# A change to a kernel

A Trainium2 kernel in raw Bass. Each change is traced through the code before it is run; then its result is given, and at the end why.

## The inputs

From the reference program:

~~~python
kernel_name = 'mk_cond_seq_d2_seqx_r2_87fb6e'
~~~

The reference program's inputs, by name, type and shape:

~~~text
x: float32 [8, 512, 512]
cond_2048: float32 [8, 1024]
mask_BxSx1_fk1: float32 [8, 512, 1]
mask_BxS_ik0: int32 [8, 512]
L0_cond_ln_w: float32 [512]
L0_cond_ln_b: float32 [512]
L0_cond_Wq: float32 [512, 512]
L0_cond_bq: float32 [512]
L0_cond_Wk: float32 [512, 512]
L0_cond_bk: float32 [512]
L0_cond_Wv: float32 [512, 512]
L0_cond_bv: float32 [512]
L0_cond_W_emb: float32 [1024, 1024]
L0_cond_b_emb: float32 [1024]
L0_cond_ln2_w: float32 [512]
L0_cond_ln2_b: float32 [512]
L0_cond_W_out: float32 [512, 512]
L0_cond_b_out: float32 [512]
L1_cond_norm_scale: float32 [512]
L1_cond_norm_bias: float32 [512]
L1_cond_Wq: float32 [512, 512]
L1_cond_bq: float32 [512]
L1_cond_Wk: float32 [512, 512]
L1_cond_bk: float32 [512]
L1_cond_Wv: float32 [512, 512]
L1_cond_bv: float32 [512]
L1_cond_film_emb_W: float32 [1024, 1024]
L1_cond_film_emb_b: float32 [1024]
L1_cond_film_norm_scale: float32 [512]
L1_cond_film_norm_bias: float32 [512]
L1_cond_film_out_W: float32 [512, 512]
L1_cond_film_out_b: float32 [512]
~~~

## The kernel

This version passes the check below. Parts that the changes do not touch are left out, as marked.

~~~python
from contextlib import ExitStack
import concourse.bass as bass
from concourse import mybir
P = 128
LAYERS = 2
B, S, D, E = 8, 512, 512, 1024
T = S // P
C = D // P
KE = E // P
UNITS = LAYERS * B
LAST = UNITS - 1
HEADS = (8, 16)
# ... lines 13 to 38 left out
def layer_of(u):
    return u // B
def tiles_of(name, unit, which=range(4)):
# ... lines 42 to 70 left out
        for before in reversed(PLACES[:here]):
# ... lines 72 to 76 left out
def build(nc, x_d, emb_d, mask0_d, mask1_d, w_d, bias_d, wemb_d, cols_d, ident_d, blocks_d, out_d):
    with ExitStack() as ctx:
# ... lines 79 to 263 left out
        x0_hi_ready, x0_lo_ready, xt_hi_ready, xt_lo_ready = sem("x0_hi_ready"), sem("x0_lo_ready"), sem("xt_hi_ready"), sem("xt_lo_ready")
        y_stats_ready, y_mv_ready, y_var_ready, y_rstd_ready = (
            sem("y_stats_ready"), sem("y_mv_ready"), sem("y_var_ready"), sem("y_rstd_ready"))
        y_scaled, z_ready, tanh_ready, h_ready = sem("y_scaled"), sem("z_ready"), sem("tanh_ready"), sem("h_ready")
        h_hi_ready, h_lo_ready, ht_hi_ready, ht_lo_ready = sem("h_hi_ready"), sem("h_lo_ready"), sem("ht_hi_ready"), sem("ht_lo_ready")
# ... lines 269 to 271 left out
        q0_ready, o0_ready = sem("q0_ready"), sem("o0_ready")
# ... lines 273 to 279 left out
        def freed_by(stage, unit):
            if stage == "V":
                return v_lo_ready if layer_of(unit) else v_biased
# ... lines 283 to 287 left out
        def _(sp):
            def load_mask(u):
# ... lines 290 to 293 left out
                sp.dma_start(mask_add[:, u % 2, :], mask_d[layer_of(u), u % B:u % B + 1, :].broadcast_to([P, S])).then_inc(mask_loaded, 16)
# ... lines 295 to 313 left out
                src = x_d[u] if u < B else out_d[u - B]
                sp.dma_start(xu(u), src.rearrange("(t p) d -> p t d", p=P)).then_inc(x_loaded[u % XR], 16)
            def load_rows(u):
                layer = layer_of(u)
                sp.wait_ge(film_stored, 64 * (layer + 1))
                sp.dma_start(rows_now[:], film_d[layer, u % B:u % B + 1].broadcast_to([P, 2, D])).then_inc(rows_loaded, 16)
            def store_table(layer):
                sp.wait_ge(film_ready, layer + 1)
                for c in range(C):
                    rows = film_part[c].start
                    out = film_d[layer].rearrange("b n (j c e) -> c b n j e", j=2, c=C)[c]
                    sp.dma_start(out, film[rows:rows + B].rearrange("b n (j e) -> b n j e", j=2)).then_inc(film_stored, 16)
            def turn(out, source, ready, value, turned):
                sp.wait_ge(ready, value)
                sp.sem_inc(turn_allowed, 1)
                sp.dma_start_transpose(out, source).then_inc(turned, 16)
            def blocks_of(out):
                return out.rearrange("p (n m) -> p n m", m=P)
            def turn_h(u):
                if u == 1:
                    sp.wait_ge(v_lo_ready, 4)
                else:
                    sp.wait_ge(done["O"], 4 * (u - 1))
                sp.wait_ge(h_lo_ready, 4 * u)
                turn(ht_hi.rearrange("p t c m -> p (t c) m"), flat_h[0], h_hi_ready, 4 * u, ht_hi_ready)
                turn(ht_lo.rearrange("p t c m -> p (t c) m"), flat_h[1], h_lo_ready, 4 * u, ht_lo_ready)
            def turn_k(u):
                if u == 0:
                    sp.wait_ge(q0_ready, 1)
                turn(blocks_of(kt_hi), kq_hi[:], k_hi_ready, 4 * (u + 1), kt_hi_ready)
                turn(blocks_of(kt_lo), k_lo, k_lo_ready, 4 * (u + 1), kt_lo_ready)
            def turn_x(u, j):
                sp.wait_ge(done["V" if u in Q_FIRST else "Q"], 4 * u + 2 * j + 2)
                if (u, j) == (0, 1):
                    sp.wait_ge(xt_hi_ready, 16)
                    sp.wait_ge(xt_lo_ready, 16)
                for out, source, ready, turned in ((xt_hi, flat_x[0], xp_hi_ready, xt_hi_ready), (xt_lo, flat_x[1], xp_lo_ready, xt_lo_ready)):
                    turn(out[:, 2 * j:2 * j + 2].rearrange("p t c m -> p (t c) m"), source[:, 2 * j * D:2 * (j + 1) * D],
                         ready, 4 * u + 2 * j + 2, turned)
            def turn_q(u):
                sp.wait_ge(kt_hi_ready, 16 * (u + 1))
                sp.wait_ge(kt_lo_ready, 16 * (u + 1))
                if u == LAST:
                    half = 2 * D
                    turn(blocks_of(qt_hi)[:, 0:8], kq_hi[:, 0:half], q_hi_ready, 4 * u + 2, qt_hi_ready)
                    turn(blocks_of(qt_lo)[:, 0:8], q_lo[:, 0:half], q_lo_ready, 4 * u + 2, qt_lo_ready)
                    turn(blocks_of(qt_hi)[:, 8:16], kq_hi[:, half:2 * half], q_hi_ready, 4 * u + 4, late_qt_hi)
                    turn(blocks_of(qt_lo)[:, 8:16], q_lo[:, half:2 * half], q_lo_ready, 4 * u + 4, late_qt_lo)
                    return
                turn(blocks_of(qt_hi), kq_hi[:], q_hi_ready, 4 * (u + 1), qt_hi_ready)
                turn(blocks_of(qt_lo), q_lo, q_lo_ready, 4 * (u + 1), qt_lo_ready)
            def first_step():
                load_x(2)
                load_mask(1)
                turn_k(0)
                turn_x(0, 0)
                turn_q(0)
                turn_x(0, 1)
            def step(u):
                if u == 1:
                    store_table(0)
                    load_x(3)
                    sp.dma_start(v_column[:], bias_d[1][0].rearrange("(c p) -> p c", p=P), allow_slow_non_contiguous=True).then_inc(v_column_loaded, 16)
                    for dst, src in zip((bias_q[1], bias_o[1]), bias_d[1][1:]):
                        load_row(dst[:], src, row_bias_loaded[1])
                elif u < LAST - 1:
                    sp.wait_ge(out_stored, 16 * (u - 1))
                    load_x(u + 2)
                if u == 4:
                    store_table(1)
                if u < LAST:
                    load_mask(u + 1)
                if u == PREP - 1:
                    sp.wait_ge(o0_ready, 1)
                    load_w(1, K_)
                elif u == PREP:
                    sp.wait_ge(film_half, 4)
                    load_w(1, V_)
                elif u == PREP + 2:
                    sp.wait_ge(w_ready[1], 1)
                    load_w(1, Q_)
# ... lines 395 to 402 stand in the diff
                load_rows(u)
                if u < LAST:
                    turn_x(u, 0)
                turn_q(u)
                if u < LAST:
                    turn_x(u, 1)
                    sp.wait_ge(x_new, 4 * u)
                    sp.dma_start(out_d[(u - 1) % B].rearrange("(t p) d -> p t d", p=P), xu(u - 1)).then_inc(out_stored, 16)
            for t in range(T):
                sp.dma_start(xt(0, t), x_d[0, t * P:t * P + P, :]).then_inc(x0_loaded[t], 16)
            load_w(0, K_)
            load_w(0, Q_)
            sp.dma_start(mask_add[:, 0, :], mask0_d[0:1, :].broadcast_to([P, S])).then_inc(mask0_loaded, 16)
            load_w(0, V_)
            sp.dma_start(blocks[:], blocks_d).then_inc(blocks_loaded, 16)
            load_x(1)
            load_row(bias_v[:], bias_d[0][0], v_bias_loaded)
            for dst, src in zip((bias_q[0], bias_o[0]), bias_d[0][1:]):
                load_row(dst[:], src, row_bias_loaded[0])
            load_film_w(0, 0)
            load_film_w(0, 1)
            sp.wait_ge(w_ready[0], 4)
            sp.wait_ge(shift_part, 1)
            load_w(0, O_)
            first_step()
            for u in range(1, UNITS):
                step(u)
            for unit, tiles, new, count in ((LAST - 1, (0, 1), x_new, 4 * LAST - 2), (LAST - 1, (2, 3), x_added, 2), (LAST, (0,), x_added, 3),
                                            (LAST, (1,), x_added, 4), (LAST, (2,), x_new, 4 * LAST - 1), (LAST, (3,), x_new, 4 * LAST)):
# ... lines 432 to 436 left out
        def _(pe):
# ... lines 438 to 473 left out
                        nc.tensor.matmul(outs[i], hi[:, c, i * P:i * P + P], xt_lo[:, :, c, :], start=False, stop=False)
                for i in range(C):
                    for c in range(C):
                        if i == 0:
                            pe.wait_ge(w_ready[0], c + 1)
                        last = nc.tensor.matmul(outs[i], lo[:, c, i * P:i * P + P], xt_hi[:, :, c, :], start=False, stop=(c == C - 1))
                    last.then_inc(done["K"], 1)
                    if i == 1:
                        shift_sums(0, K_)
                shift_sums(0, Q_)
                shift_parts(0, V_)
                sum_w(0, V_)
            def project_keys(u, tiles=range(C), between=lambda i: None):
                hi, lo = w_hi[layer_of(u)][K_], w_lo[layer_of(u)][K_]
                for i in tiles:
                    f = slice(i * P, i * P + P)
                    out = take_bank("K", i, u).rearrange("p (t m) -> p t m", t=T)
                    product(out, split_pairs(lambda c: hi[:, c, f], lambda c: lo[:, c, f],
                                             lambda c: xt_hi[:, :, c, :], lambda c: xt_lo[:, :, c, :])).then_inc(done["K"], 1)
                    between(i)
            def keys_of_first_half(u, i):
                hi, lo = w_hi[layer_of(u)][K_], w_lo[layer_of(u)][K_]
                out = take_bank("K", i, u).rearrange("p (t m) -> p t m", t=T)
                pe.wait_ge(xt_hi_ready, 32 * u - 16)
                pe.wait_ge(xt_lo_ready, 32 * u - 16)
                f = slice(i * P, i * P + P)
                for c in range(C):
                    for n, (w, xs) in enumerate(((hi, xt_hi), (hi, xt_lo), (lo, xt_hi))):
                        nc.tensor.matmul(out[:, 0:2, :], w[:, c, f], xs[:, 0:2, c, :], start=(c == n == 0), stop=False)
# ... lines 503 to 510 stand in the diff
                    f = slice(i * P, i * P + P)
                    for c in range(C):
                        for w in (hi, lo):
                            nc.tensor.matmul(outs[i][:, 2:4, :], w[:, c, f], xt_hi[:, 2:4, c, :], start=False, stop=False)
                pe.wait_ge(xt_lo_ready, 32 * u)
                for i in range(2):
                    f = slice(i * P, i * P + P)
                    for c in range(C):
                        last = nc.tensor.matmul(outs[i][:, 2:4, :], hi[:, c, f], xt_lo[:, 2:4, c, :], start=False, stop=(c == C - 1))
                    last.then_inc(done["K"], 1)
            def project_tokens(name, unit, m, a_hi, a_lo, tiles=range(T), between=lambda i: None, at=()):
                hi, lo = w_hi[layer_of(unit)][m], w_lo[layer_of(unit)][m]
                for i in tiles:
                    out = take_bank(name, i, unit)
                    product(out, split_pairs(lambda c: a_hi[:, i, c, :], lambda c: a_lo[:, i, c, :],
                                             lambda c: hi[:, c, :], lambda c: lo[:, c, :]), at).then_inc(done[name], 1)
                    between(i)
            def output(unit, tiles=range(T), between=lambda i: None, at=()):
                project_tokens("O", unit, O_, ht_hi, ht_lo, tiles, between, at)
            def ln2_in_rows():
                pe.wait_ge(cols_loaded, 16)
                for layer in range(LAYERS):
                    for n, at in enumerate((LN2_W, LN2_B)):
                        for c in range(C):
                            column = cols[:, layer, at + c:at + c + 1].broadcast_to([P, 32])
                            out = ring[5][film_part[c], (2 * layer + n) * P:(2 * layer + n) * P + P]
                            last = nc.tensor.matmul(out, column, ident[:], start=True, stop=True)
                last.then_inc(ln2_turned, 1)
            def film_product(layer, half):
                if layer:
                    pe.wait_ge(h_ready, 8)
# ... lines 542 to 601 left out
            def attention(u):
                pe.wait_ge(kt_hi_ready, 16 * (u + 1))
                pe.wait_ge(kt_lo_ready, 16 * (u + 1))
                pe.wait_ge(v_lo_ready, 4 * (u + 1))
                if u:
                    pe.wait_ge(att_ready, att_count(u - 1))
                for c in range(C):
                    f = slice(c * P, c * P + P)
                    k_parts = (lambda t: tile(kt_hi, c, t), lambda t: tile(kt_lo, c, t))
                    v_parts_t = (lambda t: v_hi[:, t, f], lambda t: v_lo[:, t, f])
                    left, right = (k_parts, v_parts_t) if layer_of(u) == 0 else (v_parts_t, k_parts)
                    last = pairs_of_heads(c, split_pairs(*left, *right))
                last.then_inc(att_summed, 1)
# ... lines 615 to 632 left out
            def attend(u):
                pe.wait_ge(qt_hi_ready, 16 * (u + 1))
                if u not in Q_FIRST:
                    pe.wait_ge(att_lo_ready, att_count(u))
                for pair in ((0, 1), (2, 3)):
                    take_bank("Y", pair[0], u)
                    if u == LAST and pair[0] == 2:
                        pe.wait_ge(late_qt_hi, 16)
                    if u == 0 and pair[0] == 2:
                        pe.wait_ge(first_rows_ready, C)
                    for t in pair:
                        for c in range(C):
                            if u in Q_FIRST and t == 0:
                                pe.wait_ge(att_lo_ready, (att_count(u - 1) if u else 0) + c + 1)
                            for n, part in enumerate((att_hi, att_lo)):
                                for j in range(2):
                                    g = slice(j * HALF, j * HALF + HALF)
                                    nc.tensor.matmul(y_at(t)[:, j, c * HALF:c * HALF + HALF], tile(qt_hi, t, c)[g, :], part[g, c, g],
                                                     start=(t % 2 == c == n == 0), stop=False)
                    if pair[0] == 0:
                        pe.wait_ge(qt_lo_ready, 16 * (u + 1))
                    elif u == LAST:
                        pe.wait_ge(late_qt_lo, 16)
                    for t in pair:
                        for c in range(C):
                            for j in range(2):
                                g = slice(j * HALF, j * HALF + HALF)
                                last = nc.tensor.matmul(y_at(t)[:, j, c * HALF:c * HALF + HALF], tile(qt_lo, t, c)[g, :], att_hi[g, c, g],
                                                        start=False, stop=(t == pair[1] and c == C - 1))
                        last.then_inc(done["Y"], 1)
            def first_unit():
# ... lines 664 to 675 left out
                keys_of_first_half(1, 0)
                keys_of_first_half(1, 1)
                first_attention()
                first_rows()
                sum_w(0, O_)
                attend(0)
            def step(u):
                shifted = PREPARED[1][u - PREP] if PREP <= u < PREP + 3 else None
                def with_q(i):
                    if u == 2 and i < 2:
                        film_product(1, i)
                    if shifted is not None and i == 0:
                        pe.wait_ge(h_ready, 4 * u)
                        shift_parts(1, shifted)
                    elif shifted is not None and i == 2:
                        shift_sums(1, shifted)
                def with_o(i):
                    if u == 2 and i == 3:
                        bound_film(1)
                    if PREP <= u < PREP + 4 and i == 3:
                        sum_w(1, PREPARED[1][u - PREP])
                if u == B:
                    pe.wait_ge(w_ready[1], 1)
                keys_by_halves(u)
                project_keys(u, (2, 3))
                if u == B:
                    pe.wait_ge(w_ready[1], 2)
                project_tokens("V", u, V_, xt_hi, xt_lo)
                if u == B:
                    pe.wait_ge(w_ready[1], 3)
# ... lines 706 to 715 stand in the diff
                pe.wait_ge(ht_lo_ready, 16 * u)
                output(u - 1, between=with_o)
                attend(u)
            def last_unit(u):
                keys_by_halves(u)
                project_keys(u, (2, 3))
                project_tokens("Q", u, Q_, xt_hi, xt_lo)
                project_tokens("V", u, V_, xt_hi, xt_lo)
                pe.wait_ge(ht_hi_ready, 16 * u)
                pe.wait_ge(ht_lo_ready, 16 * u)
                output(u - 1, (0,))
                pe.wait_ge(h_ready, 4 * u)
                attention(u)
                output(u - 1, (1,))
                attend(u)
                output(u - 1, (2,))
                output(u - 1, (3,), at=((4, lambda: turn_h(0)),))
            def turn_h(t):
                out = (att_ps[:].rearrange("p c n -> p (c n)"), film_ps[:])[t % 2]
                if t < 2:
                    pe.wait_ge(att_ready, att_count(LAST))
                    pe.wait_ge(h_ready, 4 * LAST)
                else:
                    pe.wait_ge(h_lo_ready, 4 * LAST + t - 1)
                pe.wait_ge(h_ready, 4 * LAST + t + 1)
                for c in range(C):
                    last = nc.tensor.transpose(out[:, c * P:c * P + P], kt_or_y[:, t, c * P:c * P + P], ident[:])
                last.then_inc(h_turned, 1)
            def last_output(t, at=()):
                pe.wait_ge(h_hi_ready, 4 * LAST + t + 1)
                pe.wait_ge(h_lo_ready, 4 * LAST + t + 1)
                output(LAST, (t,), at=at)
# ... lines 748 to 766 left out
            last_output(0, ((6, lambda: turn_h(1)),))
            last_output(1, ((7, lambda: turn_h(2)),))
            last_output(2, ((7, lambda: turn_h(3)),))
            last_output(3)
        @block.vector
        def _(dve):
# ... lines 773 to 915 left out
            def masked_keys(u, i):
# ... lines 917 to 921 left out
                nc.vector.tensor_tensor_reduce(k_or_qt[:, i, :], bank("K", i, u), mask_add[:, u % 2, :], scale_down[:, layer_of(u), K_:K_ + 1],
                                               -3.4e38, ALU.add, ALU.max, k_max[:, i:i + 1]).then_inc(k_masked, 1)
            def key_shift(u):
                bias_k = cols[:, layer_of(u), B_K:B_K + C]
# ... lines 926 to 941 left out
            def values(u, t):
                layer = layer_of(u)
# ... lines 944 to 958 left out
            def by_head(a, u):
                return a.rearrange("p (h e) -> p h e", h=HEADS[layer_of(u)])
            def wide(a, u):
                heads = HEADS[layer_of(u)]
                return a[:, 0:heads].unsqueeze(2).broadcast_to([P, heads, D // heads])
            def queries(u, t):
                layer, heads = layer_of(u), HEADS[layer_of(u)]
# ... lines 966 to 973 left out
            def mask_attention(u):
                layer = layer_of(u)
# ... lines 976 to 990 left out
            def query_sums(u, tiles=range(T)):
                layer, heads = layer_of(u), HEADS[layer_of(u)]
# ... lines 993 to 995 left out
            def query_recip(u):
                layer, heads = layer_of(u), HEADS[layer_of(u)]
# ... lines 998 to 1006 left out
            def residual(unit, t):
                layer = layer_of(unit)
                dve.wait_ge(x_biased, 4 * (unit + 1))
                dve.wait_ge(done["O"], 4 * unit + t + 1)
                nc.vector.scalar_tensor_tensor(out=xt(unit, t), in0=bank("O", t, unit), scalar=down_o[:, layer:layer + 1],
                                               in1=xt(unit, t), op0=ALU.mult, op1=ALU.add).then_inc(x_new, 1)
            def attended(u, t):
                half = HEADS[layer_of(u)] // 2
# ... lines 1015 to 1043 left out
            def gate(unit, t):
                assert unit != LAST
                dve.wait_ge(tanh_ready, 4 * unit + t + 1)
                nc.vector.scalar_tensor_tensor(out=y_of(unit)[:, t, :], in0=tanh_at(unit, t), scalar=1.0, in1=y_of(unit)[:, t, :],
                                               op0=ALU.add, op1=ALU.mult).then_inc(h_ready, 1)
# ... lines 1049 to 1059 left out
            def keys_beside_h(u):
# ... lines 1061 to 1067 left out
                gate(u - 1, 0)
# ... lines 1069 to 1071 left out
                gate(u - 1, 1)
                for i in range(C):
                    low_keys(u, i)
                gate(u - 1, 2)
                gate(u - 1, 3)
# ... lines 1077 to 1100 left out
                    low_keys(0, i)
                fold(0, V_)
                queries(0, 1)
                queries(0, 2)
                values(0, 0)
                queries(0, 3)
                values(0, 1)
                rows_of_film(0)
                find_film_peak(0)
                values(0, 2)
                find_peak(0, O_)
                values(0, 3)
                film_scales(0)
                last_value_low()
                dve.wait_ge(blocks_loaded, 16)
                mask_attention(0)
                query_sums(0)
                query_recip(0)
                def scales_of_output():
                    find_scale(0, O_)
                    output_scale(0)
                attended_all(0, scales_of_output)
            def second_keys_beside_h():
                masked_keys(1, 0)
                masked_keys(1, 1)
                affine(0, 0)
                masked_keys(1, 2)
                masked_keys(1, 3)
                key_shift(1)
                for t in range(1, T):
# ... lines 1131 to 1143 stand in the diff
                    second_keys_beside_h()
                else:
                    keys_beside_h(u)
                for t in range(2 if u == 1 else 0, T):
                    values(u, t)
                for t in range(T):
# ... lines 1150 to 1159 stand in the diff
                        find_film_peak(1)
                    elif prepares is not None and t == 1:
                        find_peak(1, prepares)
                if prepares is not None:
                    find_scale(1, prepares)
                attended_all(u)
                if prepares == O_:
                    output_scale(1)
                    v_scales(1)
                if u == 2:
                    film_scales(1)
            def last_unit(u):
                keys_beside_h(u)
                for t in range(T):
                    queries(u, t)
                values(u, 2)
                values(u, 3)
                query_sums(u)
                mask_attention(u)
                query_recip(u)
                residual(u - 1, 0)
                residual(u - 1, 1)
                down = scale_down[:, 1, FILM:FILM + 1]
                link(nc.vector.tensor_scalar(z_down[:], down, 2.0, None, ALU.mult))
                link(nc.vector.tensor_scalar(h_up[:], scale_up[:, 1, FILM:FILM + 1], 1.0, None, ALU.mult))
                nc.vector.memset(spare[:, 6:7], 0.0).then_inc(h_up_ready, 1)
            def last_h_low(t):
                dve.wait_ge(h_hi_ready, 4 * LAST + t + 1)
                nc.vector.scalar_tensor_tensor(out=ht_lo[:, t], in0=turned_h(t), scalar=h_up[:], in1=ht_hi[:, t], op0=ALU.mult,
                                               op1=ALU.subtract).then_inc(h_lo_ready, 1)
            def tail():
# ... lines 1191 to 1199 left out
                residual(LAST, 2)
                residual(LAST, 3)
# ... lines 1202 to 1230 left out
        def _(act):
# ... lines 1232 to 1281 left out
            def normalise(unit):
                act.wait_ge(x_affine_ready, unit + 2)
                if unit > 1:
                    act.wait_ge(q_lo_ready, 4 * (unit - 1))
                    act.wait_ge(q_summed, 4 * (unit - 1))
                    act.wait_ge(xt_hi_ready, 32 * (unit - 1))
# ... lines 1288 to 1297 left out
            def exponent_of_keys(u, i):
                act.wait_ge(k_shift_ready, u + 1)
                nc.scalar.activation(k_or_qt[:, i, :], k_or_qt[:, i, :], ACT.Exp, bias=k_shift[:, i:i + 1],
                                     accum_out=k_sum[:, i:i + 1]).then_inc(k_exp, 1)
            def high_keys(u):
                act.wait_ge(k_recip_ready, u + 1)
                if u:
                    act.wait_ge(qt_hi_ready, 16 * u)
                for i in range(C):
                    nc.scalar.activation(kq_hi[:, i * S:i * S + S], k_or_qt[:, i, :], ACT.Copy, scale=k_recip[:, i:i + 1]
                                         ).then_inc(k_hi_ready, 1)
            def tanh_of(unit, t):
                layer = layer_of(unit)
                act.wait_ge(z_ready, 4 * unit + t + 1)
                if t >= 2:
                    act.wait_ge(h_ready, 4 * unit + t - 1)
                elif t == 0:
                    act.wait_ge(att_ready, att_count(unit))
                elif unit == 0 or PREP <= unit < PREP + 4:
                    act.wait_ge(w_scale_ready, 4 + (unit - PREP + 1 if unit else 0))
                elif unit == 2:
                    act.wait_ge(film_ready, 2)
                nc.scalar.activation(tanh_at(unit, t), y_of(unit)[:, t, :], ACT.Tanh, scale=scale_down[:, layer, FILM:FILM + 1]
                                     ).then_inc(tanh_ready, 1)
            def last_silu(t):
# ... lines 1323 to 1325 left out
                nc.scalar.activation(kt_or_y[:, t, :], kt_or_y[:, t, :], ACT.Silu, scale=z_down[:]).then_inc(h_ready, 1)
            def high_h(unit, t):
                act.wait_ge(h_ready, 4 * unit + t + 1)
                if t == 0 and unit:
                    act.wait_ge(ht_hi_ready, 16 * unit)
                elif t == 0:
                    act.wait_ge(x_squared, 8)
                nc.scalar.copy(hp_hi[:, t, :], y_of(unit)[:, t, :]).then_inc(h_hi_ready, 1)
            def high_values(u, tiles):
                layer = layer_of(u)
                if u > 1:
                    act.wait_ge(x_squared, 4 * min(u + 1, LAST))
                if u == LAST:
                    act.wait_ge(xt_hi_ready, 32 * LAST)
                    act.wait_ge(xt_lo_ready, 32 * LAST)
                for t in tiles:
                    if u == LAST and t < 2:
                        act.wait_ge(done["V"], 4 * u + t + 1)
                        nc.scalar.activation(v_of(u)[:, t, :], bank("V", t, u), ACT.Copy, scale=scale_down[:, layer, V_:V_ + 1]
                                             ).then_inc(v_full, 1)
                        act.wait_ge(v_full, t + 1)
                        nc.scalar.copy(v_hi[:, t, :], v_of(u)[:, t, :]).then_inc(v_hi_ready, 1)
                    elif layer:
                        act.wait_ge(done["V"], 4 * u + t + 1)
                        nc.scalar.activation(v_hi[:, t, :], bank("V", t, u), ACT.Copy, scale=scale_down[:, layer, V_:V_ + 1]
                                             ).then_inc(v_hi_ready, 1)
                    else:
                        v = v_of(u)[:, t, :]
                        act.wait_ge(v_biased, 4 * u + t + 1)
                        nc.scalar.activation(v, v, ACT.Copy, scale=mask_cols[:, u * T + t:u * T + t + 1]).then_inc(v_masked, 1)
                        act.wait_ge(v_masked, 4 * u + t + 1 - (u > 0))
                        nc.scalar.copy(v_hi[:, t, :], v).then_inc(v_hi_ready, 1)
            def last_value_high():
                act.wait_ge(v_biased, T)
                nc.scalar.activation(v_hi[:, T - 1, :], v_of(0)[:, T - 1, :], ACT.Copy, scale=mask_cols[:, T - 1:T]).then_inc(v_hi_ready, 1)
            def exponent_of_queries(u, t):
                act.wait_ge(q_centred, 4 * u + t + 1)
                if layer_of(u):
                    act.wait_ge(xp_lo_ready, 4 * min(u + 1, LAST))
                elif u:
                    act.wait_ge(v_lo_ready, 4 * u + t + 1)
                nc.scalar.activation(q[:, t, :], bank("Q", t, u), ACT.Exp, bias=ln_one[:]).then_inc(q_exp, 1)
            def halve_queries(u, t):
                if t == 0:
                    act.wait_ge(kt_hi_ready, 16 * (u + 1))
                    act.wait_ge(k_lo_ready, 4 * (u + 1))
                act.wait_ge(q_exp, 4 * u + t + 1)
                nc.scalar.copy(kq_hi[:, t * D:t * D + D], q[:, t, :]).then_inc(q_hi_ready, 1)
            def high_queries(u, t):
                exponent_of_queries(u, t)
                halve_queries(u, t)
            def high_attention(u):
                if u in Q_FIRST:
                    for c in range(C):
                        act.wait_ge(att_ready, (att_count(u - 1) if u else 0) + c + 1)
                        nc.scalar.copy(att_hi[:, c, :], att[:, c, :]).then_inc(att_hi_ready, 1)
# ... lines 1382 to 1387 stand in the diff
                    exponent_of_keys(u, i)
                tanh_of(u - 1, 1)
                high_keys(u)
                high_h(u - 1, 0)
# ... lines 1392 to 1399 stand in the diff
                act.wait_ge(first_rows_spread, 1)
                out = rows_now[:].rearrange("p n (j c e) -> p n j c e", j=2, c=C)
                for c in range(C):
                    at = c % 2 * 2 * P
                    nc.scalar.copy(out[:, :, :, c, :], ring[4 + c // 2][:, at:at + 2 * P].rearrange("p (n j e) -> p n j e", n=2, j=2)
                                   ).then_inc(first_rows_ready, 1)
            def first_unit():
                copy_shift(0, K_)
                store_mask(1)
                store_mask(0)
                x_sums(1)
                copy_shift(0, Q_)
                scale_and_split(0, Q_)
                x_squares(1)
                copy_shift(0, V_)
                for i in range(C):
                    exponent_of_keys(0, i)
                act.wait_ge(w_scale_ready, prepared(0, V_))
                nc.scalar.activation(bias_v[:], bias_v[:], ACT.Copy, scale=scale_up[:, 0, V_BOUND:V_BOUND + 1]).then_inc(v_bias_up, 1)
                split_high(V_)
                high_keys(0)
                exponent_of_queries(0, 0)
                normalise(1)
                halve_queries(0, 0)
                high_queries(0, 1)
                high_queries(0, 2)
                high_values(0, (0,))
                high_queries(0, 3)
                high_values(0, (1,))
                x_sums(2, (0,))
                high_values(0, (2,))
                x_sums(2, (1,))
                last_value_high()
                x_sums(2, (2, 3))
                x_squares(2, (0,))
                high_attention(0)
                x_squares(2, (1,))
                copy_first_rows()
                x_squares(2, (2, 3))
                load_film_w(1, 0)
            def step(u):
                prepares = PREPARED[1][u - PREP] if PREP <= u < PREP + 3 else None
                normalise(u + 1)
# ... lines 1443 to 1450 stand in the diff
                    high_queries(u, t)
                high_attention(u)
                if PREP < u <= PREP + 3:
                    scale_and_split(1, PREPARED[1][u - PREP - 1])
                elif u == B:
                    scale_and_split(1, O_)
                if u + 2 < UNITS:
                    x_sums(u + 2)
                    x_squares(u + 2)
            def last_unit(u):
                h_beside_keys(u)
                high_queries(u, 0)
                high_values(u, (0,))
                high_queries(u, 1)
                high_values(u, (1,))
                high_queries(u, 2)
                high_values(u, (2,))
                high_queries(u, 3)
                high_values(u, (3,))
                high_attention(u)
            def scale_output(unit, t, n):
                act.wait_ge(done["O"], 4 * unit + t + 1)
                if n == 0:
                    act.wait_ge(q_summed, 4 * UNITS)
                    act.wait_ge(q_lo_ready, 4 * UNITS)
                layer = layer_of(unit)
                nc.scalar.activation(v_or_q[:, n, :], bank("O", t, unit), ACT.Copy, scale=down_o[:, layer:layer + 1]).then_inc(o_scaled, 1)
            def last_high_h(t):
                act.wait_ge(h_turned, t + 1)
# ... lines 1480 to 1519 left out
        def _(pool):
# ... lines 1521 to 1548 left out
            def add_bias(u):
                layer = layer_of(u)
# ... lines 1551 to 1554 left out
            def low_h(unit, tiles=range(T)):
                if unit:
                    pool.wait_ge(ht_lo_ready, 16 * unit)
                else:
                    pool.wait_ge(xp_lo_ready, 4)
                for t in tiles:
                    pool.wait_ge(h_hi_ready, 4 * unit + t + 1)
                    nc.gpsimd.tensor_tensor(hp_lo[:, t, :], y_of(unit)[:, t, :], hp_hi[:, t, :], ALU.subtract).then_inc(h_lo_ready, 1)
            def low_values(u, tiles=range(T)):
                for t in tiles:
                    pool.wait_ge(v_hi_ready, 4 * u + t + 1)
                    nc.gpsimd.tensor_tensor(v_lo[:, t, :], v_of(u)[:, t, :], v_hi[:, t, :], ALU.subtract).then_inc(v_lo_ready, 1)
            def low_x(unit, t):
                if t == 0:
                    pool.wait_ge(xt_lo_ready, 32 * (unit - 1))
                pool.wait_ge(xp_hi_ready, 4 * (unit - 1) + t + 1)
                nc.gpsimd.tensor_tensor(xp_lo[:, t, :], xh_of(unit)[:, t, :], xp_hi[:, t, :], ALU.subtract).then_inc(xp_lo_ready, 1)
            def low_queries(u, tiles=range(T)):
                for t in tiles:
                    pool.wait_ge(q_hi_ready, 4 * u + t + 1)
                    nc.gpsimd.tensor_tensor(q_lo[:, t * D:t * D + D], q[:, t, :], kq_hi[:, t * D:t * D + D], ALU.subtract
                                            ).then_inc(q_lo_ready, 1)
            def low_attention(u):
                if u in Q_FIRST:
                    for c in range(C):
                        pool.wait_ge(att_hi_ready, (att_count(u - 1) if u else 0) + c + 1)
                        nc.gpsimd.tensor_tensor(att_lo[:, c, :], att[:, c, :], att_hi[:, c, :], ALU.subtract).then_inc(att_lo_ready, 1)
                    return
                pool.wait_ge(att_hi_ready, att_count(u))
                nc.gpsimd.tensor_tensor(att_lo[:], att[:], att_hi[:], ALU.subtract).then_inc(att_lo_ready, 1)
            def low_weight(layer, m, ready):
                for c in range(C):
                    pool.wait_ge(w_hi_ready, 4 * prepared(layer, m) - C + c + 1)
                    last = nc.gpsimd.tensor_tensor(w_lo[layer][m][:, c, :], stages[layer][m][:, c, :], w_hi[layer][m][:, c, :], ALU.subtract)
                last.then_inc(ready, 1)
            def first_unit():
                x_mean(1)
                low_weight(0, Q_, q0_ready)
                x_norm(1)
                for t in range(T):
                    low_x(1, t)
                pool.wait_ge(shift_summed, folded(0, V_))
                low_queries(0)
                low_values(0, (0, 1, 2))
                x_mean(2)
                low_attention(0)
                x_norm(2)
            def step(u):
                y_power(u - 1, 0)
                low_x(u + 1, 0)
                low_x(u + 1, 1)
                y_power(u - 1, 1)
                low_x(u + 1, 2)
# ... lines 1608 to 1625 stand in the diff
                    add_bias(LAST)
                if PREP < u <= PREP + 3:
                    low_weight(1, PREPARED[1][u - PREP - 1], w_ready[1])
                elif u == B:
                    low_weight(1, O_, w_ready[1])
                if u + 2 < UNITS:
                    x_mean(u + 2)
                    x_norm(u + 2)
            def last_unit(u):
                y_power(u - 1, 0)
                y_power(u - 1, 1)
                low_h(u - 1)
                low_queries(u, (0,))
                low_values(u, (0,))
                low_queries(u, (1,))
                low_values(u, (1,))
                low_queries(u, (2, 3))
                low_attention(u)
            def add_output(unit, t, n):
                pool.wait_ge(x_biased, 4 * (unit + 1))
                pool.wait_ge(o_scaled, n + 1)
                nc.gpsimd.tensor_tensor(xt(unit, t), xt(unit, t), v_or_q[:, n, :], ALU.add).then_inc(x_added, 1)
            def last_power(t):
                if t:
                    pool.wait_ge(y_mv_ready, 4 * LAST + t + 1)
                    nc.gpsimd.tensor_scalar(y_var[:, t:t + 1], y_mean_var[:, t, 1:2], EPS, None, ALU.add).then_inc(y_var_ready, 1)
                pool.wait_ge(y_var_ready, 2 * LAST + t + 1)
                nc.gpsimd.tensor_tensor(y_rstd[:, t:t + 1], y_var[:, t:t + 1], minus_half[:, t:t + 1], ALU.pow).then_inc(y_rstd_ready, 1)
            pool.wait_ge(consts_ready, 1)
            first_x_power(0)
# ... lines 1656 to 1711 left out
~~~

## The check

Each version is built for the chip and then run in the instruction-level simulator with its race detector on. The run must end, and the outputs must be finite and agree with the reference within bounds. A version can fail by a data race, a semaphore race, a deadlock, NaN or inf, wrong values, a read of memory that it has not written, or a refusal by the build. The simulator fills memory that was never written with NaN and refuses most reads of bytes that still belong to an earlier tile.

## Change 1, to the kernel above

~~~diff
--- before.py
+++ after.py
@@ -395,8 +395,12 @@
                 elif u == PREP + 3:
                     sp.wait_ge(w_ready[1], 2)
                     load_w(1, O_)
-                turn_k(u)
-                turn_h(u)
+                if u == 1:
+                    turn_h(u)
+                    turn_k(u)
+                else:
+                    turn_k(u)
+                    turn_h(u)
                 sp.wait_ge(z_ready, 4 * u)
                 if PREP <= u < PREP + 3:
                     sp.wait_ge(shift_summed, 3 + u - PREP + 1)
@@ -503,8 +507,9 @@
             def keys_by_halves(u):
                 hi, lo = w_hi[layer_of(u)][K_], w_lo[layer_of(u)][K_]
                 outs = [bank("K", i, u).rearrange("p (t m) -> p t m", t=T) for i in range(2)]
+                if u > 2:
+                    keys_of_first_half(u, 0)
                 if u > 1:
-                    keys_of_first_half(u, 0)
                     keys_of_first_half(u, 1)
                 pe.wait_ge(xt_hi_ready, 32 * u)
                 for i in range(2):
@@ -706,10 +711,18 @@
                 project_tokens("Q", u, Q_, xt_hi, xt_lo, between=with_q)
                 if shifted is not None:
                     pe.wait_ge(shift_folded, folded(1, shifted))
+                if u == 1:
+                    pe.wait_ge(o0_ready, 1)
+                    pe.wait_ge(ht_hi_ready, 16)
+                    pe.wait_ge(ht_lo_ready, 16)
+                    output(0)
+                    pe.wait_ge(h_ready, 4)
+                    attention(1)
+                    keys_of_first_half(2, 0)
+                    attend(1)
+                    return
                 pe.wait_ge(h_ready, 4 * u)
                 attention(u)
-                if u == 1:
-                    pe.wait_ge(o0_ready, 1)
                 if u == B + 1:
                     pe.wait_ge(w_ready[1], 4)
                 pe.wait_ge(ht_hi_ready, 16 * u)
@@ -1131,13 +1144,12 @@
                     affine(0, t)
                 gate(0, 0)
                 key_sums(1)
-                gate(0, 1)
+                for t in range(1, T):
+                    gate(0, t)
                 values(1, 0)
                 values(1, 1)
                 for i in range(C):
                     low_keys(1, i)
-                gate(0, 2)
-                gate(0, 3)
             def step(u):
                 prepares = PREPARED[1][u - PREP] if PREP <= u < PREP + 4 else None
                 if u == 1:
@@ -1150,10 +1162,14 @@
                     queries(u, t)
                     if PREP <= u < PREP + 3 and t == 2:
                         fold(1, prepares)
+                if u == 1:
+                    residual(0, 0)
+                    residual(0, 1)
+                    residual(0, 2)
                 mask_attention(u)
                 query_sums(u)
                 query_recip(u)
-                for t in range(T):
+                for t in range(3 if u == 1 else 0, T):
                     residual(u - 1, t)
                     if u == 2 and t == 1:
                         rows_of_film(1)
@@ -1382,6 +1398,15 @@
                     return
                 act.wait_ge(att_ready, att_count(u))
                 nc.scalar.copy(att_hi[:], att[:]).then_inc(att_hi_ready, 1)
+            def h_beside_second_keys():
+                tanh_of(0, 0)
+                for i in range(C):
+                    exponent_of_keys(1, i)
+                for t in range(1, T):
+                    tanh_of(0, t)
+                    high_h(0, t - 1)
+                high_h(0, 3)
+                high_keys(1)
             def h_beside_keys(u):
                 tanh_of(u - 1, 0)
                 for i in range(C):
@@ -1392,8 +1417,6 @@
                 tanh_of(u - 1, 2)
                 high_h(u - 1, 1)
                 tanh_of(u - 1, 3)
-                if u == 1:
-                    high_values(1, (0,))
                 high_h(u - 1, 2)
                 high_h(u - 1, 3)
             def copy_first_rows():
@@ -1443,8 +1466,11 @@
                 if u == 1:
                     load_film_w(1, 1)
                     scale_and_split(0, O_)
-                h_beside_keys(u)
-                high_values(u, range(int(u == 1), T))
+                if u == 1:
+                    h_beside_second_keys()
+                else:
+                    h_beside_keys(u)
+                high_values(u, range(T))
                 if prepares is not None:
                     copy_shift(1, prepares)
                 for t in range(T):
@@ -1608,18 +1634,12 @@
                 low_x(u + 1, 3)
                 if u == 1:
                     low_weight(0, O_, o0_ready)
-                if u == 1:
-                    low_h(0, (0, 1))
-                    low_values(1, (0,))
-                    low_h(0, (2, 3))
-                    low_values(1, (1, 2, 3))
-                else:
-                    low_h(u - 1)
-                    if layer_of(u) == 0:
-                        low_values(u)
-                low_queries(u)
+                low_h(u - 1)
                 if u == 1:
                     add_bias(0)
+                if layer_of(u) == 0:
+                    low_values(u)
+                low_queries(u)
                 low_attention(u)
                 add_bias(u)
                 if u == LAST - 1:
~~~

### Trace

1. Hunks in order.
 - SP `step`: for u == 1, `turn_h` goes before `turn_k` (ht, kt, h/k semaphores).
 - PE `keys_by_halves`: for u == 2, half 0 is no longer issued there (K bank 0 of unit 2).
 - PE `step(1)`: `output(0)` precedes `attention(1)`, then `keys_of_first_half(2, 0)`, `attend(1)`, `return` (O, att, K and Y banks).
 - DVE `second_keys_beside_h`: gates 1 to 3 precede `values(1, 0)`.
 - DVE `step(1)`: residuals 0 to 2 of unit 0 precede `mask_attention(1)`.
 - ACT: new `h_beside_second_keys`; `high_values(1, (0,))` leaves the middle of the h work.
 - Pool: for u == 1, all of `low_h(0)`, then `add_bias(0)`, then low values and low queries.

2. ACT against DVE. ACT issues tanh(0,0), four key exponents, tanh 1, h 0, tanh 2, h 1, tanh 3, h 2, h 3, `high_keys(1)`. DVE issues `key_shift(1)`, affine 1 to 3, gate 0, `key_sums(1)`, gates 1 to 3. `tanh_of(0,1)` needs w_scale_ready 4, and `attended_all(0, scales_of_output)` carries the scale work in unit 0. `high_h(0,0)` needs h_ready 1, from gate 0, which needs tanh_ready 1. `tanh_of(0,2)` needs h_ready 1. `high_h(0,1)` needs 2, from gate 1, which needs tanh_ready 2. `tanh_of(0,3)` needs h_ready 2. `high_h(0,2)` needs 3 and `high_h(0,3)` needs 4, from gates 2 and 3 on tanh 3 and 4. `key_sums(1)` uses exponents that ACT issued before any of these. No cycle is found.

3. Is a tanh slot overwritten too soon? Slots 2 and 3 wait for h_ready 1 and 2, the gates of tiles 0 and 1. Those lines are unchanged, and gates now run earlier relative to values. That direction adds no exposure in the printed lines.

4. `high_keys(1)` follows h 3 and waits for k_recip_ready 2 and qt_hi_ready 16. `key_sums(1)` precedes gate 1, so it is reached. DVE then runs `values(1,0)`, `values(1,1)`, then `low_keys(1, i)`. Those values need done["V"] 5 and 6; PE's V follows K in `step(1)` and waits for nothing later in DVE in the printed lines.

5. SP. `turn_h(1)` waits v_lo_ready 4, h_lo_ready 4 and h_hi_ready 4. Does any of these need kt of unit 1? Pool's `low_h(0)` comes after the y powers, `low_x(2, ..)` and `low_weight(0, O_)`, fed by ACT's `normalise(2)` and `scale_and_split(0, O_)`, both issued before the h work. None waits for `turn_k(1)`. Then `turn_k(1)` takes k_hi_ready 8 and k_lo_ready 8 from step 4.

6. What did the old order lend `turn_h(1)`? It came after k_lo_ready 8 and k_hi_ready 8. Its own sources hp_hi and hp_lo are still covered by the two h counts, and its destination has the explicit v_lo_ready wait. Any aliasing of ht with other storage is in left-out lines. All these transposes come from SP, one stream; the Trainium skill's corruption hazard concerns two streams.

7. Pool. `low_h(0)` needs h_hi 1 to 4 (step 2). `add_bias(0)` then writes unit 0's x; its own waits are left out. Its consumer waits: `dve.wait_ge(x_biased, 4 * (unit + 1))`, so 4. `low_values(1)` needs v_hi 5 to 8 from ACT's `high_values(1, range(T))`, after DVE values 2 and 3. v_masked: unit 0 gives 3, so tile 0 of unit 1 makes 4, and the wait is 4+0+1-1 = 4. It matches.

8. ACT queries of unit 1. `exponent_of_queries(1,t)` waits v_lo 5+t, so the shared v/q storage stays guarded. `halve_queries(1,0)` waits kt_hi 32 and k_lo 8, both reached by step 5. Nothing there waits for O or attention.

9. PE `step(1)`. After Q come o0_ready 1, ht 16 and 16, then `output(0)`. The O banks come from `take_bank`, whose lines are left out; earlier holders in unit 1 are K, V or Q tiles, whose DVE consumers (masked keys, values, queries) are all issued before the first residual. DVE's `residual(0, 0..2)` needs done["O"] 1 to 3 and x_biased 4, then `mask_attention(1)`. PE issues `output(0)` entirely before `attention(1)`, so residuals do not wait on attention. The old PE order would have deadlocked such residuals; the new one agrees with DVE.

10. `attention(1)`: kt 32, v_lo 8, att_ready of unit 0 and h_ready 4 all hold without the residuals. The waits on ht and o0_ready moved up with `output(0)`; the unit-B+1 wait and shift wait do not concern u = 1. The default `between` skips `with_o`, whose u == 2 branch does not apply; the PREP branch would need PREP ≤ 1, against `load_w(1, K_)` at step PREP-1 inside `step(u)` from u = 1.

11. `keys_of_first_half(2, 0)` waits xt_hi and xt_lo at 32*2-16 = 48. Unit 0's two halves give 32, `turn_x(1,0)` gives 48. That turn waits done["Q"] 6 and xp counts 6. It is issued before `turn_q(1)` and waits for nothing from `attend(1)`. The Q wait also protects unit 1's xt tiles 0 and 1 from overwrite, since V and Q tiles 0, 1 precede it on PE. `turn_x(1,1)` writes tiles 2 and 3 only, which this product does not read.

12. Could its bank be one that Y of unit 1 needs, or one released only after `attend(1)`? PLACES is left out and unchanged. A unit takes 4 K, 4 V, 4 Q, 4 O and two Y pairs, 18 takes; the names `ring[5]`, `att_ps` and `film_ps` suggest six rotating banks. A plain rotation would put K0(2) where O0(0) was, 6 takes earlier, and Y in the two others. This is an inference. The early `residual(0, 0)` fits it: that frees O0 before `mask_attention(1)`. The K group stays open during `attend(1)`; PSUM rules forbid another group's start in the same bank and quadrants.

13. At u = 2, `keys_by_halves(2)` issues half 0 only for `u > 2`, so K0 is started once; K1 is started there. The second-half products use start=False, on both, and done["K"] rises in order. At u = 3, both halves are issued as before.

14. Residual loop at u = 1: tiles 0 to 2 early, tile 3 from `range(3, T)`. x_new reaches 4 once, in tile order, so SP's `x_new, 4` store of unit 0 still follows all four. Residual writers of x_new stay on DVE.

15. Weighing. Every printed chain closes and the waits moved with their readers. The riskiest access is K0(2)'s early bank, which `take_bank` guards and one of the early residuals releases; xt is closed by `pe.wait_ge(xt_hi_ready, 32 * u - 16)`. The remaining doubt is the unseen bank table, which could turn it into a deadlock. The forecast is that the version passes.

Verdict before the run: it passes the check (chance of passing: 75 in 100).

### Result

The version failed with a semaphore race.

~~~text
SemaphoreRace: PE (I-1706) waits for semaphore $212 xt_hi_ready >= 48, which can be met by SP (I-143) (incremented it to 48) and also by SP (I-158) (incremented it to 64): on hardware the wait may pass after either.
~~~

## Trying a fix

PE's wait comes from `keys_of_first_half(2, 0)`, whose `32 * u - 16` is 48. SP reaches 48 with `turn_x(1, 0)` (I-143) and 64 with `turn_x(1, 1)` (I-158). The new PE `step(1)` issues that wait before `attend(1)`. Formerly it followed `attend(1)` and its `qt_hi_ready` and `qt_lo_ready` waits at 32, on transposes issued after `turn_x(1, 0)`; those likely settled the count beforehand. Now nothing orders the increment to 64 after the wait or after the counted increments, since partial increments of two DMAs can mix. Unit 0 has this early wait too, guarded in `turn_x` by waits for 16 before the second half. A repair can supply the same for unit 1, at 48. Both semaphores need it, as `xt_lo_ready` has the same slip. A wait on SP leaves PE's new order intact.

~~~diff
--- before.py
+++ after.py
@@ -345,7 +345,7 @@
             def turn_x(u, j):
                 sp.wait_ge(done["V" if u in Q_FIRST else "Q"], 4 * u + 2 * j + 2)
-                if (u, j) == (0, 1):
-                    sp.wait_ge(xt_hi_ready, 16)
-                    sp.wait_ge(xt_lo_ready, 16)
+                if u < 2 and j == 1:
+                    sp.wait_ge(xt_hi_ready, 32 * u + 16)
+                    sp.wait_ge(xt_lo_ready, 32 * u + 16)
                 for out, source, ready, turned in ((xt_hi, flat_x[0], xp_hi_ready, xt_hi_ready), (xt_lo, flat_x[1], xp_lo_ready, xt_lo_ready)):
                     turn(out[:, 2 * j:2 * j + 2].rearrange("p t c m -> p (t c) m"), source[:, 2 * j * D:2 * (j + 1) * D],
~~~

For unit 1, SP issues the second-half transposes only after both counts reach 48, so every increment towards 64 follows those PE counts. Unit 0 keeps its value of 16. The waits need only transposes that SP has already issued, so they add no cycle. The remaining risk is a second fault hidden by the first, above all in the bank taken early by K tile 0 of unit 2 or in left-out aliases of ht. Chance of passing: 85 in 100.

The patched version passed the check.

The pass confirms that holding SP until 48 removes the race, and the early `residual(0, 0)` and K bank bring no failure here; nothing was run on a chip. The patch cures the fault and keeps the whole change. It gives up the overlap of unit 1's two half transposes into xt. No run tested the `xt_lo_ready` line alone, nor what the earlier `qt_hi_ready` and `qt_lo_ready` waits supplied.

## Why change 1 failed

An increment that a wait did not count is safe when it is ordered after the wait, or after the increments that the wait counted. Before the change, the likely protection was PE's wait for the later `turn_q(1)` transposes.

A chip is exposed too. By the Trainium skill's DMA page, a DMA's engines finish independently, and with two in flight on one semaphore the later one's increments can fill the count while the earlier data is stale.

The trace in hindsight. Step 11 went wrong. It counted "Unit 0's two halves give 32, `turn_x(1,0)` gives 48" and then examined `turn_x(1,1)` only as a writer of tiles 2 and 3, not as a second increment of the same semaphore. The guard for `(u, j) == (0, 1)` was the hint: it serves the early call `keys_of_first_half(1, 0)` inside `first_unit`.

Step 9 also claimed that the old PE order would have deadlocked the early residuals. The printed waits of `attention(1)` include `att_count(u - 1)`, unit 0's count, and no residual of unit 0, so that claim has no support. Step 15 closed xt with the very wait that raced.

To carry over. When a wait for an intermediate count is moved earlier, list every later increment of the same semaphore and find what orders each one after that wait, or after the increments that the wait counts, unless an earlier wait of the same engine has already settled the count.
